# A change to a kernel

A Trainium2 kernel in raw Bass. Each change is traced through the code before it is run; then its result is given, and at the end why.

## The inputs

From the reference program:

~~~python
kernel_name = 'mk_early_fusion_d1_tok_img1024_r4_550f61'
~~~

The reference program's inputs, by name, type and shape:

~~~text
x: float32 [16, 3, 256, 256]
txt: float32 [16, 128, 256]
L0_tok_scharr: float32 [2, 1, 3, 3]
L0_attn_qkv_w: float32 [768, 256]
L0_attn_qkv_b: float32 [768]
L0_attn_proj_w: float32 [256, 256]
L0_attn_proj_b: float32 [256]
L0_ffn_gate_w: float32 [8, 256]
L0_ffn_gate_b: float32 [8]
L0_ffn_w1: float32 [8, 256, 352]
L0_ffn_b1: float32 [8, 352]
L0_ffn_w3: float32 [8, 256, 352]
L0_ffn_b3: float32 [8, 352]
L0_ffn_w2: float32 [8, 352, 256]
L0_ffn_b2: float32 [8, 256]
L0_ffn_sw1: float32 [256, 352]
L0_ffn_sb1: float32 [352]
L0_ffn_sw3: float32 [256, 352]
L0_ffn_sb3: float32 [352]
L0_ffn_sw2: float32 [352, 256]
L0_ffn_sb2: float32 [256]
~~~

## The kernel

This version passes the check below. Parts that the changes do not touch are left out, as marked.

~~~python
from contextlib import ExitStack
import concourse.bass as bass
from concourse import mybir
F32 = mybir.dt.float32
F16 = mybir.dt.float16
U32 = mybir.dt.uint32
I32 = mybir.dt.int32
ALU = mybir.AluOpType
ACT = mybir.ActivationFunctionType
AX = mybir.AxisListType.X
P = 128
IMG = 256
C = 256
KC = C // P
HEADS, HD = 16, 16
QUADS, G = 4, 4
WINDOW = 64
SCALE = HD ** -0.5
SPAN = P + WINDOW
# ... lines 20 to 34 left out
def program(nc, x, txt, scharr, qkv_w, qkv_b, proj_w, proj_b, gate_w, gate_b, w1, b1, w3, b3, w2, b2,
# ... lines 36 to 40 left out
    T = (IMG + txt.shape[1]) // P
    N = T * P
# ... lines 43 to 49 left out
    with ExitStack() as ctx:
        def sb(name, shape, dt=F32):
            return ctx.enter_context(nc.sbuf_tensor(name, shape, dt))
        ps = ctx.enter_context(nc.psum_tensor("ps", [P, 8, 512], F32))
        before = sb("before", [P, E, E])
# ... lines 55 to 59 left out
        bias1 = sb("bias1", [P, HC, EA])
        bias3 = sb("bias3", [P, HC, EA])
        one_v = sb("one_v", [P, 1])
        one_p = sb("one_p", [P, 64])
        one_a = sb("one_a", [P, 1])
        zero = sb("zero", [P, 1])
        eps = sb("eps", [P, 1])
        place = sb("place", [P, B * T, 2])
        dest = sb("dest", [P, B * T, 2], U32)
        wts = sb("wts", [P, B * T, 2])
        counts = sb("counts", [P, E], F16)
        padidx = sb("padidx", [P, 2, E], U32)
        zrow = sb("zrow", [P, C])
        tile_i = sb("tile_i", [P, E], I32)
        tile_f = sb("tile_f", [P, E])
        back = sb("back", [P, E])
        tile_cum = sb("tile_cum", [1, E])
        tile_red = sb("tile_red", [1, 4, NT])
        tile_tab = sb("tile_tab", [1, 2, NT], I32)
        w1_h = sb("w1_h", [P, EA, KC, HID], F16)
        w1_l = sb("w1_l", [P, EA, KC, HID], F16)
        w3_h = sb("w3_h", [P, EA, KC, HID], F16)
        w3_l = sb("w3_l", [P, EA, KC, HID], F16)
        w2_h = sb("w2_h", [P, EA, HC, C], F16)
        w2_l = sb("w2_l", [P, EA, HC, C], F16)
        with ExitStack() as pa:
            def sa(name, shape, dt=F32):
                return pa.enter_context(nc.sbuf_tensor(name, shape, dt))
            stage = sa("stage", [P, 2 * NW + HC * C])
# ... lines 89 to 95 stand in the diff
            filt = sa("filt", [P, 18])
            band_h = sa("band_h", [P, 6, P], F16)
            band_l = sa("band_l", [P, 6, P], F16)
            seam_w = sa("seam_w", [P, 2, P], F16)
            seam = sa("seam", [64, IMG], F16)
            seam_part = sa("seam_part", [P, 1])
            bq4 = sa("bq4", [P, 6])
            bv = sa("bv", [P, C])
            pb = sa("pb", [P, C])
            gb = sa("gb", [P, E])
            qkvT_h = sa("qkvT_h", [P, KC, 3 * C], F16)
            qkvT_l = sa("qkvT_l", [P, KC, 3 * C], F16)
            projT_h = sa("projT_h", [P, KC, C], F16)
            projT_l = sa("projT_l", [P, KC, C], F16)
            gateT_h = sa("gateT_h", [P, KC, E], F16)
            gateT_l = sa("gateT_l", [P, KC, E], F16)
            xin = sa("xin", [P, 2, 3, IMG])
            gray = xin[:, :, 0]
            gray_h = sa("gray_h", [P, 2, IMG + 2], F16)
            gray_l = sa("gray_l", [P, 2, IMG + 2], F16)
            ab = sa("ab", [P, 2, IMG])
            h = sa("h", [P, T, C])
            hp = sa("hp", [P, 2, T, C])
            stats = sa("stats", [P, 2, T, 6])
            mv = sa("mv", [P, 2, T, 2])
            std = sa("std", [P, 2, T])
            rstd = sa("rstd", [P, 2, T])
            xn1 = sa("xn1", [P, T, C])
            xT_h = sa("xT_h", [P, KC, N], F16)
# ... lines 125 to 133 left out
            prob = sa("prob", [P, 2, G, 512])
# ... lines 135 to 143 left out
            rs = sa("rs", [P, T, G])
# ... lines 145 to 147 left out
            h1 = sa("h1", [P, T, C])
            xn2 = sa("xn2", [P, 2, T, C])
# ... lines 150 to 189 left out
        s = {n: ctx.enter_context(nc.semaphore(n)) for n in (
            "consts", "consts2", "nat_in", "rb_in", "pads", "ones", "ident_h", "setup_t", "setup_h", "setup_l",
            "bias_done", "filt_done", "chain", "w_in", "w_hi", "w_lo",
            "x_in", "txt_in", "gsum", "gray", "gray_hi", "gray_lo", "seam", "conv", "absd", "edge", "hp", "var1", "std1", "rst1", "xn1", "xT", "xTh", "xTl",
            "qk", "q_ev", "vps", "vaug", "q_hi", "k_hi", "q_lo", "k_lo", "smax", "mx", "mxT", "aug", "st", "exp", "av",
            "rs", "ao", "aoT", "aoh", "aol", "pj", "h1", "var2", "std2", "rst2", "xn2", "xT2", "x2h", "x2l",
            "lg", "rmax", "lgs", "rexp", "chosen", "pos", "rt", "pp", "idx", "h1s", "h1_out", "x2_out", "scat",
# ... lines 197 to 239 left out
        def _(sp):
# ... lines 241 to 245 left out
            for dst, src in ((ident, k_ident), (shift, k_shift), (seam_sel, k_seam_sel), (seam_part, k_seam_part), (parity, k_parity), (mask_a, k_mask_a), (mask_t, k_mask_t),
                             (aug_l, k_aug_l), (aug_c, k_aug_c)):
                sp.dma_start(dst[:], src).then_inc(s["consts"], 16)
# ... lines 249 to 252 left out
            def load_txt(n):
                need(sp, s["hp"], n)
                need(sp, s["xn1"], n)
# ... lines 256 to 258 left out
            for dst, src in ((bv, row(qkv_b[2 * C:3 * C])), (pb, row(proj_b)), (sb2b, row(sb2)), (gb, row(gate_b))):
                sp.dma_start(dst[:, :], src.to_broadcast([P, src.shape[1]])).then_inc(s["consts2"], 16)
            for dst, src in ((before, k_before), (tri, k_tri), (ebase, k_ebase), (padbase, k_pad)):
                sp.dma_start(dst[:], src).then_inc(s["consts2"], 16)
            sp.wait_ge(s["pads"], 2)
            for dst, be, bs in ((rows_b1, b1, sb1), (rows_b3, b3, sb3)):
                f = dst[:, :, :].rearrange("e c p -> e (c p)")
# ... lines 266 to 279 left out
            def store(n):
                need(sp, s["h1s"], n + 1)
                sp.dma_start(h1_d[n], h1[:, :, :]).then_inc(s["h1_out"], 16)
                need(sp, s["x2l"], n + 1)
                sp.dma_start(x2_d[n], x2[:, :, :, :]).then_inc(s["x2_out"], 16)
            def body(i, par, back1, back2, last):
# ... lines 286 to 338 left out
        def _(pe):
# ... lines 340 to 357 left out
            pe.wait_ge(s["ident_h"], 1)
            pe.wait_ge(s["consts2"], 16 * N_CONST2)
            def conv(n, f, filters=range(2)):
                pe.wait_ge(s["gray_lo"], n + 1)
                pe.wait_ge(s["seam"], 128 * n + 128)
                for q in filters:
                    o = ps[:, FB + f, q * IMG:(q + 1) * IMG]
                    for dx in range(3):
                        i = 3 * q + dx
                        nc.tensor.matmul(o, band_h[:, i, :], gray_h[:, f, dx:dx + IMG], start=dx == 0, stop=False)
                        nc.tensor.matmul(o, band_h[:, i, :], gray_l[:, f, dx:dx + IMG], start=False, stop=False)
                        nc.tensor.matmul(o, band_l[:, i, :], gray_h[:, f, dx:dx + IMG], start=False, stop=False)
                    r = slice(32 * f, 32 * f + 12)
                    last = nc.tensor.matmul(o, seam_w[r, q, :], seam[r, :],
                                            start=False, stop=True)
                if q == 1:
                    last.then_inc(s["conv"], 1)
            def turn_rows(src, sem):
                for k in range(KC):
                    for t in range(T):
                        last = nc.tensor.transpose(ps[:, FB + k, t * P:(t + 1) * P], src[:, t, k * P:(k + 1) * P], ident[:, :])
# ... lines 379 to 381 left out
                    w = slice(c * P, (c + 1) * P)
                    last = mm3(ps[:, FB + (c < 2), 0:N], qkvT_h[:, k, w], qkvT_l[:, k, w], xT_h[:, k, :], xT_l[:, k, :],
                               k == 0, k == KC - 1)
                last.then_inc(s["qk"], 1)
            def by_rows(lh, ll, rh, rl, sem, tiles=range(T)):
                for t in tiles:
                    for k in range(KC):
                        r = slice(t * P, (t + 1) * P)
                        last = mm3(ps[:, FB + t // 2, (t % 2) * C:(t % 2 + 1) * C], lh[:, k, r], ll[:, k, r],
                                   rh[:, k], rl[:, k], k == 0, k == KC - 1)
                if t == T - 1:
                    last.then_inc(sem, 1)
            def smax(n, par, q):
                need(pe, s["exp"], 16 * n + 4 * q)
                c, pr = q // 2, q % 2
                cols = [(t, 0 if t == 0 else t * P - WINDOW, (t + 1) * P, 0 if t == 0 else P + (t - 1) * SPAN) for t in range(T)]
                for t, lo, hi, at in cols:
                    for g in range(G):
                        r = slice(32 * g, 32 * g + 32)
                        nc.tensor.matmul(ps[:, g, at:at + hi - lo], q_h[r, par, pr, c, t * P:(t + 1) * P], k_h[r, par, c, lo:hi],
                                         start=t == 0, stop=False, skip_group_check=True)
                for g in range(G):
                    for t, lo, hi, at in cols:
                        last = nc.tensor.matmul(ps[:, g, at:at + hi - lo], ident_h[:, :], mask_a[:, head_of(q, g), SPAN - hi + lo:],
                                                start=False, stop=True, skip_group_check=True)
                last.then_inc(s["smax"], 1)
            def max_turn(n, q):
                pe.wait_ge(s["mx"], 4 * n + q + 1)
# ... lines 410 to 419 stand in the diff
                for step in range(4):
                    for g in range(G):
                        r = slice(32 * g, 32 * g + 32)
                        kk, qq = ((k_h[r, par, c, km], q_h[r, par, pr, c, qn]), (k_h[r, par, c, km], q_l[r, par, pr, c, qn]),
                                  (k_l[r, par, c, km], q_h[r, par, pr, c, qn]), (aug_l[r, j, q, :], aug_r[r, qn]))[step]
                        ins = nc.tensor.matmul(ps[:, g, at:at + w], kk, qq, start=False, stop=step == 3, skip_group_check=True)
# ... lines 426 to 434 stand in the diff
                    need(pe, s["ao"], 4 * n + q - 1)
                if t == 0:
                    pe.wait_ge(s["exp"], 16 * n + 4 * q + g + 1)
                hh = head_of(q, g)
                o = ps[:, 4 + q % 2, (t * G + g) * (HD + 1):(t * G + g + 1) * (HD + 1)]
                last = nc.tensor.matmul(o, prob[:, q % 2, g, t * SPAN:t * SPAN + P], v_aug[:, par, t, hh, :], start=True, stop=True)
                if t > 0:
                    last = nc.tensor.matmul(o[0:WINDOW], prob[:, q % 2, g, (t - 1) * SPAN + P:t * SPAN],
                                            v_aug[:, par, t - 1, hh, :], start=False, stop=True, skip_group_check=True)
                if g == G - 1 and t == T - 1:
                    last.then_inc(s["av"], 1)
            def attend_half(n, par, q, half):
                for g in range(2 * half, 2 * half + 2):
                    for t in range(T):
                        attend(n, par, q, g, t)
            def gate(n):
                for t in range(T):
                    for k in range(KC):
                        r = slice(t * P, (t + 1) * P)
                        last = mm3(ps[:, FB + 1, C + t * E:C + (t + 1) * E], x2[:, 0, k, r], x2[:, 1, k, r], gateT_h[:, k, :], gateT_l[:, k, :],
                                   k == 0, k == KC - 1)
                last.then_inc(s["lg"], 1)
            def position(n):
                pe.wait_ge(s["chosen"], n + 1)
                need(pe, s["pp"], n)
                for t in range(T):
                    o = ps[:, FB + 1, N + t * E:N + (t + 1) * E]
                    nc.tensor.matmul(o, tri[:, 0, :], chosen[:, t, :], start=True, stop=False)
# ... lines 463 to 466 left out
            def front_x(n):
                pe.wait_ge(s["xn1"], n + 1)
                turn_rows(xn1, s["xT"])
            def value(tiles):
                by_rows(xT_h, xT_l, qkvT_h[:, :, 2 * C:], qkvT_l[:, :, 2 * C:], s["vps"], tiles)
            def tail_logits(n):
                pe.wait_ge(s["x2l"], n + 1)
                gate(n)
            conv(0, 0)
            conv(0, 1)
            pe.wait_ge(s["absd"], 2)
            front_x(0)
            pe.wait_ge(s["xTl"], 1)
            qk(0, 2)
            qk(0, 0)
            pe.wait_ge(s["k_lo"], 1)
            pe.wait_ge(s["q_ev"], 1)
            qk(0, 3)
            qk(0, 1)
            pe.wait_ge(s["q_lo"], 2)
            def body(i, par, back1, back2, last):
                smax(i, par, 0)
                if back1:
                    attend_half(i - 1, 1 - par, 3, 0)
                pe.wait_ge(s["k_lo"], 2 * i + 2)
                pe.wait_ge(s["q_ev"], 2 * i + 2)
                if back2:
                    tail_logits(i - 2)
                value(range(2))
                max_turn(i, 0)
                masks_and_first(i, par, 0)
                value(range(2, T))
# ... lines 499 to 508 stand in the diff
                smax(i, par, 1)
                attend_half(i, par, 0, 0)
                if not last:
                    conv(i + 1, 1, (1,))
                max_turn(i, 1)
                masks_and_first(i, par, 1)
                if not last:
                    pe.wait_ge(s["absd"], 2 * i + 4)
                if back2:
                    position(i - 2)
                if back1:
                    pe.wait_ge(s["ao"], 4 * i)
# ... lines 521 to 528 stand in the diff
                attend_half(i, par, 0, 1)
                pe.wait_ge(s["q_lo"], 4 * i + 4)
                smax(i, par, 2)
# ... lines 532 to 537 stand in the diff
                masks_and_first(i, par, 2)
                if not last:
                    pe.wait_ge(s["xTl"], i + 2)
                    qk(i + 1, 2)
                scores(i, par, 2, 1)
                scores(i, par, 2, 2)
                if not last:
                    qk(i + 1, 0)
                attend_half(i, par, 1, 1)
                smax(i, par, 3)
                attend_half(i, par, 2, 0)
                if not last:
                    pe.wait_ge(s["k_lo"], 2 * i + 3)
                    pe.wait_ge(s["q_ev"], 2 * i + 3)
                if back1:
                    pe.wait_ge(s["xn2"], i)
                    turn_rows(xn2[:, 1 - par], s["xT2"])
                max_turn(i, 3)
                masks_and_first(i, par, 3)
                if back1:
                    pe.wait_ge(s["x2l"], i)
                if not last:
                    qk(i + 1, 3)
                scores(i, par, 3, 1)
                scores(i, par, 3, 2)
                if not last:
                    qk(i + 1, 1)
                attend_half(i, par, 2, 1)
                if not last:
# ... lines 567 to 574 left out
            pe.wait_ge(s["pp"], B - 1)
# ... lines 576 to 578 left out
            pe.wait_ge(s["h1"], 2 * B)
            pe.wait_ge(s["xn2"], B)
            turn_rows(xn2[:, (B - 1) % 2], s["xT2"])
# ... lines 582 to 584 left out
            pe.wait_ge(s["pp"], B)
# ... lines 586 to 655 left out
        def _(act):
            act.wait_ge(s["consts"], 16 * N_CONST)
            act.wait_ge(s["ones"], 1)
            nc.scalar.copy(ident_h[:, :], ident[:, :]).then_inc(s["ident_h"], 1)
            act.wait_ge(s["setup_t"], 1)
            for j in range(8):
                for k in range(KC):
                    at = j * KC + k
                    dst = qkvT_h[:, k, j * P:(j + 1) * P] if j < 6 else projT_h[:, k, (j - 6) * P:(j - 5) * P]
                    nc.scalar.copy(dst, ps[:, at // 4, P * (at % 4):P * (at % 4 + 1)])
# ... lines 666 to 671 left out
            def edge_abs(n, f):
                act.wait_ge(s["conv"], 2 * n + f + 1)
                need(act, s["edge"], 2 * n + f)
                nc.scalar.activation(ab[:, :, :], ps[:, FB + f, :].rearrange("p (q w) -> p q w", q=2), ACT.Abs, scale=0.5).then_inc(s["absd"], 1)
            def root(n, k):
                act.wait_ge(s["var1" if k == 0 else "var2"], n + 1)
                nc.scalar.activation(std[:, k, :], mv[:, k, :, 1], ACT.Sqrt, bias=eps[:, :]).then_inc(s["std1" if k == 0 else "std2"], 1)
# ... lines 679 to 692 left out
            def softmax_exp(n, q):
                for g in range(G):
# ... lines 695 to 699 left out
                act.wait_ge(s["aoT"], n + 1)
                nc.scalar.copy(aoT_h[:, :, :], ps[:, FB:FB + 2, 0:N]).then_inc(s["aoh"], 1)
            def x2_high(n):
                act.wait_ge(s["xT2"], n + 1)
                need(act, s["x2_out"], 16 * n)
                nc.scalar.copy(x2[:, 0], ps[:, FB:FB + 2, 0:N]).then_inc(s["x2h"], 1)
            def gate_exp(n):
                act.wait_ge(s["lgs"], n + 1)
                nc.scalar.activation(rex[:, :, :], lgs[:, :, :], ACT.Exp).then_inc(s["rexp"], 1)
            def gray_high(n):
                act.wait_ge(s["gray"], n + 1)
                need(act, s["conv"], 2 * n)
                need(act, s["seam"], 128 * n)
                nc.scalar.copy(gray_h[:, :, 1:IMG + 1], gray).then_inc(s["gray_hi"], 1)
            gray_high(0)
            edge_abs(0, 0)
            edge_abs(0, 1)
            root(0, 0)
            gray_high(1)
            xt_high(0)
            qk_out(0, 0, 0)
            q_high(0, 0, 0)
            def body(i, par, back1, back2, last):
                qk_out(i, par, 1)
                q_high(i, par, 1)
                if back2:
                    gate_exp(i - 2)
                softmax_exp(i, 0)
                if not last:
                    edge_abs(i + 1, 0)
                    edge_abs(i + 1, 1)
                if back1:
                    ao_high(i - 1)
                if not last:
                    root(i + 1, 0)
                softmax_exp(i, 1)
                if not last:
                    xt_high(i + 1)
                if back1:
                    root(i - 1, 1)
                softmax_exp(i, 2)
                if not last:
                    qk_out(i + 1, 1 - par, 0)
                    q_high(i + 1, 1 - par, 0)
                if back1:
                    x2_high(i - 1)
                softmax_exp(i, 3)
                if after_next(i):
                    gray_high(i + 2)
            images(act, body)
            gate_exp(B - 2)
            ao_high(B - 1)
            root(B - 1, 1)
            x2_high(B - 1)
            gate_exp(B - 1)
            act.wait_ge(s["tab"], 1)
            def up_bias(n, par, c, e, width, nm):
                m = rows_of(c)
                o = (par + c) % 2
                act.wait_ge(s[nm + "up"], 6 * n + 2 * c + 1)
                need(act, s[nm + "prod"], 3 * n + c - 1)
                bias = bias3[0:m, c, e:e + 1] if isinstance(e, int) else bias3[0:m, c, bass.ds(e, 1)]
                nc.scalar.activation(u3[0:m, o, 0:width], ps[0:m, 2 * o, 0:width], ACT.Identity, bias=bias).then_inc(s[nm + "u3"], 1)
            def up_silu(n, par, c, width, nm):
                m = rows_of(c)
                o = (par + c) % 2
# ... lines 766 to 801 left out
        def _(dve):
# ... lines 803 to 835 left out
            nc.vector.tensor_tensor(band_l[:, :, :], band[:, :, :], band_h[:, :, :], ALU.subtract)
            link(nc.vector.tensor_copy(seam_w[:, :, :], seam_f[:, :, :]))
            link(nc.vector.tensor_scalar(seam_w[:, :, :], seam_w[:, :, :], seam_part[:, 0:1], None, ALU.mult))
            link(nc.vector.tensor_tensor(seam_w[:, :, :], seam_f[:, :, :], seam_w[:, :, :], ALU.subtract))
            nc.vector.memset(one_v[:, :], 1.0).then_inc(s["filt_done"], 1)
            dve.wait_ge(s["setup_h"], 1)
            dve.wait_ge(s["bias_done"], 3)
            for j in range(8):
                for k in range(KC):
                    at = j * KC + k
                    w = slice(j * P, (j + 1) * P) if j < 6 else slice((j - 6) * P, (j - 5) * P)
                    lo, hi = (qkvT_l, qkvT_h) if j < 6 else (projT_l, projT_h)
                    ins = nc.vector.tensor_tensor(lo[:, k, w], ps[:, at // 4, P * (at % 4):P * (at % 4 + 1)], hi[:, k, w], ALU.subtract)
            ins.then_inc(s["setup_l"], 1)
            nc.vector.tensor_tensor(gateT_l[:, :, :], ps[:, 4, 0:KC * P].rearrange("p (k n) -> p k n", k=KC)[:, :, 0:E], gateT_h[:, :, :],
                                    ALU.subtract).then_inc(s["setup_l"], 1)
            dve.wait_ge(s["consts2"], 16 * N_CONST2)
            def to_gray(n):
                dve.wait_ge(s["x_in"], 32 * n + 32)
                need(dve, s["gray_lo"], n)
                g = gray
                nc.vector.tensor_scalar(g, g, GRAY_W[0], None, ALU.mult).then_inc(s["gsum"], 1)
                dve.wait_ge(s["gsum"], 2 * n + 1)
                nc.vector.scalar_tensor_tensor(g, xin[:, :, 1], GRAY_W[1], g, ALU.mult, ALU.add).then_inc(s["gsum"], 1)
                dve.wait_ge(s["gsum"], 2 * n + 2)
                nc.vector.scalar_tensor_tensor(g, xin[:, :, 2], GRAY_W[2], g, ALU.mult, ALU.add).then_inc(s["gray"], 1)
            def edge_sum(n, f):
                dve.wait_ge(s["absd"], 2 * n + f + 1)
                if f == 0:
                    need(dve, s["hp"], n)
                nc.vector.tensor_tensor(h[:, f, :], ab[:, 0, :], ab[:, 1, :], ALU.add).then_inc(s["edge"], 1)
            def norm(n, k, src, dst, done):
                tag = str(k + 1)
                need(dve, s["var" + tag], n)
                for t in range(T):
                    ins = nc.vector.bn_stats(stats[:, k, t, :], src[:, t, :])
                ins.then_inc(s["stat" + tag], 1)
                dve.wait_ge(s["stat" + tag], n + 1)
                nc.vector.memset(one_v[:, :], 1.0)
                for t in range(T):
                    ins = nc.vector.bn_aggr(mv[:, k, t, :], stats[:, k, t, :])
                ins.then_inc(s["var" + tag], 1)
                dve.wait_ge(s["std" + tag], n + 1)
                nc.vector.reciprocal(rstd[:, k, :], std[:, k, :]).then_inc(s["rst" + tag], 1)
                dve.wait_ge(s["rst" + tag], n + 1)
                for t in range(T):
                    ins = nc.vector.tensor_scalar(dst[:, t, :], src[:, t, :], mv[:, k, t, 0:1], rstd[:, k, t:t + 1], ALU.subtract, ALU.mult)
                ins.then_inc(done, 1)
            def norm1(n):
                dve.wait_ge(s["edge"], 2 * n + 2)
                dve.wait_ge(s["txt_in"], 16 * n + 16)
                need(dve, s["xT"], n)
                norm(n, 0, h, xn1, s["xn1"])
            def xt_low(n):
                dve.wait_ge(s["xTh"], n + 1)
                nc.vector.tensor_tensor(xT_l[:, :, :], ps[:, FB:FB + 2, 0:N], xT_h[:, :, :], ALU.subtract).then_inc(s["xTl"], 1)
            def v_out(n, par):
                dve.wait_ge(s["vps"], n + 1)
                for k, (t0, t1) in enumerate(((0, 2), (2, T))):
                    nc.vector.tensor_tensor(v_aug[:, par, t0:t1, :, 0:HD], bank_tiles(k).rearrange("p t (h d) -> p t h d", h=HEADS),
                                            bv[:, :].rearrange("p (a h d) -> p a h d", a=1, h=HEADS).to_broadcast([P, t1 - t0, HEADS, HD]),
                                            ALU.add).then_inc(s["vaug"], 1)
            def q_low(n, par, c):
                dve.wait_ge(s["q_hi"], 4 * n + 2 * c + 2)
                for pr in range(2):
                    nc.vector.scalar_tensor_tensor(q_l[:, par, pr, c], qs[:, :], parity[:, pr:pr + 1], q_h[:, par, pr, c],
                                                   ALU.mult, ALU.subtract).then_inc(s["q_lo"], 1)
            def k_low(n, par, c):
                dve.wait_ge(s["k_hi"], 2 * n + c + 1)
                nc.vector.scalar_tensor_tensor(k_l[:, par, c, :], ps[:, FB, 0:N], bq4[:, 2 + c:3 + c], k_h[:, par, c, :],
                                               ALU.add, ALU.subtract).then_inc(s["k_lo"], 1)
            def row_max(n, q):
                dve.wait_ge(s["smax"], 4 * n + q + 1)
                need(dve, s["mxT"], 4 * n + q)
                for t in range(T):
                    at, w = (0, P) if t == 0 else (P + (t - 1) * SPAN, SPAN)
                    ins = nc.vector.tensor_reduce(mx[:, t, :].rearrange("p (g r) -> p g r", g=G)[:, :, 0], ps[:, 0:G, at:at + w], AX, ALU.max)
                ins.then_inc(s["mx"], 1)
            def augment(n, q):
                dve.wait_ge(s["mxT"], 4 * n + q + 1)
                need(dve, s["st"], 16 * n + 4 * q)
                nc.vector.tensor_tensor(aug_r[:, :], aug_c[:, :], ps[:, 0, 0:N], ALU.subtract).then_inc(s["aug"], 1)
            def normalise(n, q):
                dve.wait_ge(s["av"], 4 * n + q + 1)
                need(dve, s["aoT"], n)
                need(dve, s["ao"], 4 * n + q)
                o = ps[:, 4 + q % 2, 0:T * G * (HD + 1)].rearrange("p (t g d) -> p t g d", t=T, g=G)
                nc.vector.reciprocal(rs[:, :, :], o[:, :, :, HD]).then_inc(s["rs"], 1)
                dve.wait_ge(s["rs"], 4 * n + q + 1)
                dst = ao[:, :, :].rearrange("p t (c g r d) -> p c r t g d", c=2, g=G, r=2)[:, q // 2, q % 2]
                nc.vector.tensor_tensor(dst, o[:, :, :, 0:HD],
                                        rs[:, :, :].rearrange("p t (g a) -> p t g a", a=1).to_broadcast([P, T, G, HD]),
                                        ALU.mult).then_inc(s["ao"], 1)
            def ao_low(n):
                dve.wait_ge(s["aoh"], n + 1)
                nc.vector.tensor_tensor(aoT_l[:, :, :], ps[:, FB:FB + 2, 0:N], aoT_h[:, :, :], ALU.subtract).then_inc(s["aol"], 1)
            def residual(n, par):
                dve.wait_ge(s["pj"], n + 1)
                dve.wait_ge(s["hp"], n + 1)
                need(dve, s["h1_out"], 16 * n)
                for k, (t0, t1) in enumerate(((0, 2), (2, T))):
                    nc.vector.tensor_tensor(h1[:, t0:t1, :], bank_tiles(k), hp[:, par, t0:t1, :], ALU.add).then_inc(s["h1"], 1)
            def norm2(n, par):
                dve.wait_ge(s["h1"], 2 * n + 2)
                need(dve, s["scat"], 96 * n - 96)
                norm(n, 1, h1, xn2[:, par], s["xn2"])
            def x2_low(n):
                dve.wait_ge(s["x2h"], n + 1)
                nc.vector.tensor_tensor(x2[:, 1], ps[:, FB:FB + 2, 0:N], x2[:, 0], ALU.subtract).then_inc(s["x2l"], 1)
            RT = 12
            def per_tile(v, k):
                return v.rearrange("p (t a) -> p t a", a=1).to_broadcast([P, T, k])
            def route(n):
                k = [0]
                def then(ins):
                    k[0] += 1
                    ins.then_inc(s["rt"], 1)
                    dve.wait_ge(s["rt"], RT * n + k[0])
                dve.wait_ge(s["lg"], n + 1)
                lg = ps[:, FB + 1, C:C + T * E].rearrange("p (t e) -> p t e", t=T)
                then(nc.vector.tensor_reduce(rmax[:, :], lg, AX, ALU.max))
                nc.vector.tensor_tensor(lgs[:, :, :], lg, per_tile(rmax[:, :], E), ALU.subtract).then_inc(s["lgs"], 1)
                dve.wait_ge(s["rexp"], n + 1)
                then(nc.vector.tensor_reduce(rsum[:, :], rex[:, :, :], AX, ALU.add))
                then(nc.vector.reciprocal(rinv[:, :], rsum[:, :]))
                then(nc.vector.tensor_tensor(score[:, :, :], rex[:, :, :], per_tile(rinv[:, :], E), ALU.mult))
                then(nc.vector.tensor_tensor(biased[:, :, :], score[:, :, :], gb[:, :].rearrange("p (a e) -> p a e", a=1).to_broadcast([P, T, E]), ALU.add))
                for t in range(T):
                    bi = biased[:, t, :]
                    other = bi.rearrange("p (a e) -> p a e", a=1).to_broadcast([P, E, E])
                    own = bi.rearrange("p (e a) -> p e a", a=1).to_broadcast([P, E, E])
                    nc.vector.tensor_tensor(cmp1[:, t], other, own, ALU.is_gt)
                    ins = nc.vector.tensor_tensor(cmp2[:, t], other, own, ALU.is_equal)
                then(ins)
                then(nc.vector.tensor_tensor(cmp2[:, :, :, :], cmp2[:, :, :, :],
                                             before[:, :, :].rearrange("p (a e) f -> p a e f", a=1).to_broadcast([P, T, E, E]), ALU.mult))
                then(nc.vector.tensor_tensor(cmp1[:, :, :, :], cmp1[:, :, :, :], cmp2[:, :, :, :], ALU.add))
                then(nc.vector.tensor_reduce(rank[:, :, :], cmp1[:, :, :, :], AX, ALU.add))
                nc.vector.tensor_scalar(chosen[:, :, :], rank[:, :, :], 1.5, None, ALU.is_lt).then_inc(s["chosen"], 1)
                nc.vector.tensor_scalar(pick[:, :, 0, :], rank[:, :, :], 0.0, None, ALU.is_equal)
                then(nc.vector.tensor_scalar(pick[:, :, 1, :], rank[:, :, :], 1.0, None, ALU.is_equal))
                nc.vector.tensor_tensor(pickw[:, :, 0, :], pick[:, :, 0, :], score[:, :, :], ALU.mult)
                then(nc.vector.tensor_tensor(pickw[:, :, 1, :], pick[:, :, 1, :], score[:, :, :], ALU.mult))
                then(nc.vector.tensor_reduce(wts[:, bass.ds(n * T, T), :] if not isinstance(n, int) else wts[:, n * T:(n + 1) * T, :],
                                             pickw[:, :, :, :], AX, ALU.add))
                assert k[0] == RT
            PP = 4
            def places(n):
                k = [0]
                def then(ins):
                    k[0] += 1
                    ins.then_inc(s["idx"], 1)
                    dve.wait_ge(s["idx"], (PP + 1) * n + k[0])
                dve.wait_ge(s["pos"], n + 1)
                then(nc.vector.tensor_tensor(slot[:, :, :], ps[:, FB + 1, N:N + T * E].rearrange("p (t e) -> p t e", t=T),
                                             ebase[:, :].rearrange("p (a e) -> p a e", a=1).to_broadcast([P, T, E]), ALU.add))
                nc.vector.tensor_tensor(pickw[:, :, 0, :], pick[:, :, 0, :], slot[:, :, :], ALU.mult)
                nc.vector.tensor_tensor(pickw[:, :, 1, :], pick[:, :, 1, :], slot[:, :, :], ALU.mult)
                then(nc.vector.tensor_reduce(chosen_n[:, :], chosen[:, :, :].rearrange("p t e -> p e t"), AX, ALU.add))
                nc.vector.tensor_tensor(counts[:, :], counts[:, :], chosen_n[:, :], ALU.add).then_inc(s["pp"], 1)
                then(nc.vector.tensor_reduce(slot_f[:, :, :], pickw[:, :, :, :], AX, ALU.add))
                need(dve, s["scat"], 96 * n)
                then(nc.vector.tensor_copy(place[:, bass.ds(n * T, T), :] if not isinstance(n, int) else place[:, n * T:(n + 1) * T, :],
                                           slot_f[:, :, :]))
                nc.vector.tensor_copy(idx[:, :, :], slot_f[:, :, :]).then_inc(s["idx"], 1)
                assert k[0] == PP
            to_gray(0)
            edge_sum(0, 0)
            edge_sum(0, 1)
            norm1(0)
            to_gray(1)
            xt_low(0)
            k_low(0, 0, 0)
            q_low(0, 0, 0)
            def body(i, par, back1, back2, last):
                k_low(i, par, 1)
                if back1:
                    normalise(i - 1, 2)
# ... lines 1014 to 1022 stand in the diff
                    normalise(i - 1, 3)
                row_max(i, 1)
                augment(i, 1)
                if not last:
# ... lines 1027 to 1036 stand in the diff
                row_max(i, 2)
                augment(i, 2)
                if not last:
                    xt_low(i + 1)
                if back1:
                    norm2(i - 1, 1 - par)
                if not last:
                    k_low(i + 1, 1 - par, 0)
                normalise(i, 1)
                row_max(i, 3)
                augment(i, 3)
                if back1:
                    x2_low(i - 1)
                if not last:
                    q_low(i + 1, 1 - par, 0)
                if after_next(i):
                    to_gray(i + 2)
            images(dve, body)
            normalise(B - 1, 2)
            normalise(B - 1, 3)
            route(B - 2)
            places(B - 2)
            ao_low(B - 1)
            residual(B - 1, 1)
            norm2(B - 1, 1)
            x2_low(B - 1)
            route(B - 1)
            places(B - 1)
# ... lines 1065 to 1183 left out
        def _(pool):
# ... lines 1185 to 1190 left out
            def plus_bias(n, par):
                pool.wait_ge(s["edge"], 2 * n + 2)
                pool.wait_ge(s["txt_in"], 16 * n + 16)
                need(pool, s["h1"], 2 * n - 2)
                nc.gpsimd.tensor_tensor(hp[:, par], h[:, :, :], pb[:, :].rearrange("p (a c) -> p a c", a=1).to_broadcast([P, T, C]),
                                        ALU.add).then_inc(s["hp"], 1)
            def shared_bias(n):
                pool.wait_ge(s["xn2"], n + 1)
                nc.gpsimd.tensor_tensor(h1[:, :, :], h1[:, :, :], sb2b[:, :].rearrange("p (a c) -> p a c", a=1).to_broadcast([P, T, C]),
# ... lines 1200 to 1203 left out
            def scatter(n, par):
                pool.wait_ge(s["idx"], (PP_ + 1) * (n + 1))
                gate()
                for t in range(T):
                    for k in range(2):
                        nc.gpsimd.indirect_dma_start(out=xs_d, out_offset=bass.IndirectOffsetOnAxis(ap=idx[:, t, k:k + 1], axis=0),
                                                     in_=xn2[:, par, t, :], in_offset=None).then_inc(s["scat"], 16)
            def weights_in(e, nth):
# ... lines 1212 to 1216 left out
                for dst, src in ((d[:, 0:NW].rearrange("p (k n) -> p k n", k=KC), a1.rearrange("(k p) n -> p k n", p=P)),
# ... lines 1218 to 1220 left out
                    pool.dma_start(dst, src).then_inc(s["w_in"], 16)
            def weights_split(e, nth):
# ... lines 1223 to 1233 left out
                for hi, lo, src in parts:
                    nc.gpsimd.tensor_copy(hi.rearrange("p a n -> p (a n)"), src).then_inc(s["w_hi"], 1)
                pool.wait_ge(s["w_hi"], len(parts) * (nth + 1))
                gate()
                for hi, lo, src in parts:
                    ins = nc.gpsimd.tensor_tensor(lo.rearrange("p a n -> p (a n)"), src, hi.rearrange("p a n -> p (a n)"), ALU.subtract)
                ins.then_inc(s["w_lo"], 4)
            PP_ = 4
            def body(i, par, back1, back2, last, e):
                if back2:
# ... lines 1244 to 1274 left out
            for z in range(2):
                for e in range(E):
                    nc.gpsimd.indirect_dma_start(out=xs_d, out_offset=bass.IndirectOffsetOnAxis(ap=padidx[:, z, e:e + 1], axis=0),
# ... lines 1278 to 1287 left out
            def gather(n, par):
# ... lines 1289 to 1292 left out
                for t in range(T):
                    for k in range(2):
                        nc.gpsimd.indirect_dma_start(out=yg[:, par, t, k, :], out_offset=None, in_=ys_d,
                                                     in_offset=bass.IndirectOffsetOnAxis(ap=idxc[:, par, t, k:k + 1], axis=0)
                                                     ).then_inc(s[f"g{par}"], 16)
            gather(0, 0)
            def body_c(n, par, last):
                if not last:
                    gather(n + 1, 1 - par)
            pairs(pool, B, body_c)
_INS = ['x', 'txt', 'L0_tok_scharr', 'L0_attn_qkv_w', 'L0_attn_qkv_b', 'L0_attn_proj_w', 'L0_attn_proj_b',
        'L0_ffn_gate_w', 'L0_ffn_gate_b', 'L0_ffn_w1', 'L0_ffn_b1', 'L0_ffn_w3', 'L0_ffn_b3', 'L0_ffn_w2', 'L0_ffn_b2',
        'L0_ffn_sw1', 'L0_ffn_sb1', 'L0_ffn_sw3', 'L0_ffn_sb3', 'L0_ffn_sw2', 'L0_ffn_sb2']
def shape_constants(B, T, E):
    import numpy as np
    heads, window, p = HEADS, WINDOW, P
    i = np.arange(p)
    eye = np.eye(p, dtype=np.float32)
    shift = np.zeros((p, 3, p), np.float32)
    for dy in range(3):
        shift[:, dy, :] = (i[:, None] == i[None, :] + dy - 1)
    seam_sel = np.zeros((p, 6, p), np.float32)
    seam_part = np.zeros((p, 1), np.float32)
    for f in range(2):
        for a in range(2):
            for b in range(2):
                for dx in range(3):
                    seam_sel[32 * f + 6 * a + 3 * b + dx, 3 * f + dx, 0 if f else p - 1] = 1
                    seam_part[32 * f + 6 * a + 3 * b + dx, 0] = b
    base = 2.0 ** (-2.0 ** (-(np.log2(heads) - 3)))
    slopes = (np.float64(base) ** np.arange(1, heads + 1, dtype=np.float32)).astype(np.float32).astype(np.float64)
    off = -30000.0
    n, m = i[:, None], np.arange(-window, p)[None, :]
    ok = (m <= n) & (n - m < window)
# ... lines 1327 to 1333 stand in the diff
            a = v.astype(np.float16)
            out.append(a)
            v = v - a.astype(np.float64)
        return out
    aug_l = np.zeros((p, T, QUADS, p), np.float16)
    aug_c = np.zeros((p, T * p), np.float16)
    for g in range(G):
        r = 32 * g
        aug_c[r + 1:r + 4] = 1
        aug_c[r + 4:r + 7] = np.arange(T * p)
        for q in range(QUADS):
            sl = slopes[head_of(q, g)]
            aug_l[r, :, q, :] = 1
            for t in range(T):
                for j, a in enumerate(parts(sl * (t * p + i))):
                    aug_l[r + 1 + j, t, q] = a
                for j, a in enumerate(parts(-sl * np.ones(1))):
                    aug_l[r + 4 + j, t, q] = a
    par = ((i[:, None] // HD) % 2 == np.arange(2)[None, :]).astype(np.float32)
    before = np.broadcast_to((np.arange(E)[None, :] < np.arange(E)[:, None]).astype(np.float32), (p, E, E)).copy()
    tri = np.ones((p, 2, p), np.float16)
    tri[:, 0, :] = i[:, None] < i[None, :]
    region = B * T * p + TW
    ebase = np.broadcast_to(np.arange(E, dtype=np.float32) * region, (p, E)).copy()
    pad = (ebase[:, None, :] + i[:, None, None] + p * np.arange(2)[None, :, None]).astype(np.float32)
    nt = tile_count(B * T * p, E)
    tile = np.broadcast_to(np.arange(nt, dtype=np.float32)[None, :, None], (1, nt, E)).copy()
    return [("ident", eye), ("shift", shift), ("seam_sel", seam_sel), ("seam_part", seam_part), ("mask_a", mask_a), ("mask_t", mask_t), ("aug_l", aug_l),
            ("aug_c", aug_c), ("parity", par), ("before", before), ("tri", tri), ("ebase", ebase), ("pad", pad), ("tile", tile)]
# ... lines 1363 to 1379 left out
~~~

## The check

Each version is built for the chip and then run in the instruction-level simulator with its race detector on. The run must end, and the outputs must be finite and agree with the reference within bounds. A version can fail by a data race, a semaphore race, a deadlock, NaN or inf, wrong values, a read of memory that it has not written, or a refusal by the build. The simulator fills memory that was never written with NaN and refuses most reads of bytes that still belong to an earlier tile.

## Change 1, to the kernel above

~~~diff
--- before.py
+++ after.py
@@ -89,7 +89,7 @@
             nat = stage[:, 0:8 * C].rearrange("p (j c) -> p j c", c=C)
             ident_h = sa("ident_h", [P, P], F16)
             mask_a = sa("mask_a", [P, HEADS, SPAN], F16)
-            mask_t = sa("mask_t", [P, 512], F16)
+            mask_t = sa("mask_t", [P, SPAN], F16)
             aug_l = sa("aug_l", [P, T, QUADS, P], F16)
             aug_c = sa("aug_c", [P, N], F16)
             parity = sa("parity", [P, 2])
@@ -410,10 +410,15 @@
                 for t in range(T):
                     last = nc.tensor.transpose(ps[:, 0, t * P:(t + 1) * P], mx[:, t, :], ident[:, :])
                 last.then_inc(s["mxT"], 1)
-            def masks(heads):
+            def masks(heads, tiles):
                 for g in heads:
-                    nc.tensor.matmul(ps[:, g, :], ident_h[:, :], mask_t[:, :], start=True, stop=False, skip_group_check=True)
+                    for j in tiles:
+                        w = min(SPAN, N - j * P)
+                        nc.tensor.matmul(ps[:, g, j * SPAN:j * SPAN + w], ident_h[:, :], mask_t[:, 0:w], start=j == 0, stop=False,
+                                         skip_group_check=True)
             def scores(n, par, q, j):
+                if 0 < j < T - 1:
+                    masks(range(G), (j,))
                 c, pr = q // 2, q % 2
                 w = min(SPAN, N - j * P)
                 km, qn, at = slice(j * P, (j + 1) * P), slice(j * P, j * P + w), j * SPAN
@@ -426,9 +431,9 @@
                         if j == T - 1 and step == 3:
                             ins.then_inc(s["st"], 1)
             def masks_and_first(n, par, q):
-                masks(range(1, G))
+                masks(range(1, G), (0, T - 1))
                 pe.wait_ge(s["aug"], 4 * n + q + 1)
-                masks(range(1))
+                masks(range(1), (0, T - 1))
                 scores(n, par, q, 0)
             def attend(n, par, q, g, t):
                 if g == 0 and t == 0:
@@ -499,10 +504,11 @@
                 scores(i, par, 0, 1)
                 scores(i, par, 0, 2)
                 pe.wait_ge(s["vaug"], 2 * i + 2)
+                if not last:
+                    conv(i + 1, 0)
                 if back2:
                     pe.wait_ge(s["lgs"], i - 1)
                 if not last:
-                    conv(i + 1, 0)
                     conv(i + 1, 1, (0,))
                 if back1:
                     attend_half(i - 1, 1 - par, 3, 1)
@@ -521,8 +527,6 @@
                     turn_rows(ao, s["aoT"])
                 scores(i, par, 1, 1)
                 scores(i, par, 1, 2)
-                if back2:
-                    pe.wait_ge(s["pp"], i - 1)
                 if back1:
                     pe.wait_ge(s["aol"], i)
                     by_rows(aoT_h, aoT_l, projT_h, projT_l, s["pj"])
@@ -532,6 +536,8 @@
                 attend_half(i, par, 1, 0)
                 if back1:
                     pe.wait_ge(s["h1"], 2 * i)
+                if back2:
+                    pe.wait_ge(s["pp"], i - 1)
                 if not last:
                     front_x(i + 1)
                 max_turn(i, 2)
@@ -1014,9 +1020,9 @@
                 row_max(i, 0)
                 augment(i, 0)
                 v_out(i, par)
+                q_low(i, par, 1)
                 if back2:
                     route(i - 2)
-                q_low(i, par, 1)
                 if not last:
                     edge_sum(i + 1, 0)
                 if back1:
@@ -1027,10 +1033,10 @@
                     edge_sum(i + 1, 1)
                 if back1:
                     ao_low(i - 1)
+                if not last:
+                    norm1(i + 1)
                 if back2:
                     places(i - 2)
-                if not last:
-                    norm1(i + 1)
                 if back1:
                     residual(i - 1, 1 - par)
                 normalise(i, 0)
@@ -1327,7 +1333,6 @@
     mask_a = np.where(ok[:, None, :], slopes[None, :, None] * (m - n)[:, None, :], off).astype(np.float16)
     m, n = i[:, None], np.arange(p + window)[None, :]
     mask_t = np.where((m <= n) & (n - m < window), 0.0, off).astype(np.float16)
-    mask_t = np.concatenate([mask_t[:, :min(SPAN, T * p - j * p)] for j in range(T)], axis=1)
     def parts(v):
         out = []
         for _ in range(3):
~~~

### Trace

1. The hunks, in order.
- H1: `mask_t` shrinks from [P, 512] to [P, SPAN] = [128, 192] fp16.
- H2: `masks` takes a tile list and writes `ps[:, g, j*SPAN : j*SPAN+w]` with `start=j == 0`. `scores` adds `masks(range(G), (j,))` for the middle tile. Banks 0 to 3.
- H3: `masks_and_first` masks tiles (0, T-1), heads 1 to 3 before the `aug` wait, head 0 after it.
- H4: PE issues `conv(i + 1, 0)` (bank FB) before the `lgs` wait.
- H5, H6: PE's `wait_ge(s["pp"], i - 1)` moves from before `by_rows(... s["pj"])` to before `front_x(i + 1)`. Bank FB+1.
- H7: DVE `q_low(i, par, 1)` moves before `route(i - 2)`.
- H8: DVE `norm1(i + 1)` moves before `places(i - 2)`.
- H9: the host `mask_t` is no longer concatenated.

2. Sizes. The body calls `scores` for j = 0, 1, 2 and `st` fires at `j == T - 1`, so T = 3 and N = 384. The old widths 192 + 192 + 128 = 512 match the old `mask_t`. The definition of FB is left out; banks 0 to 3 hold scores and 4, 5 hold `av`, so with 8 banks FB, FB+1 can only be 6, 7.

3. H1, H9: do shapes agree? `n = np.arange(p + window)` gives [128, 192], equal to the new tile. Slices `mask_t[:, 0:w]` with w = 192, 192, 128 are the pieces of the old concatenation. Space shrinks.

4. H2, H3: do the written-bits still give mask plus scores? The Trainium skill, PSUM — Partial Sum Buffer, states that a starting matmul clears the bits of the whole bank on the quadrants it writes, and that a non-starting one overwrites where bits are clear and adds where they are set. For bank g: j = 0 starts, clears the bank on all 128 partitions, writes columns 0:192. j = 2 without start overwrites 384:512. `scores(…, 0)` adds into 0:192. In `scores(…, 1)` the mask overwrites 192:384, whose bits are clear, and the four steps add. `scores(…, 2)` has no mask call (`0 < 2 < 2` is false) and adds onto 384:512. Between these calls `value`, `position`, `turn_rows` and `qk` write banks 6 and 7 only. The sums equal the old ones.

5. Is the late middle mask ordered after DVE's reads? `row_max` reads banks 0 to 3 before `mx`, which `max_turn` waits for. `augment` reads `ps[:, 0, 0:N]` before `aug`, waited for in `masks_and_first`, earlier on PE than `scores(…, 1)`. The new neighbours are PE matmuls, which complete in program order. ACT's `softmax_exp` body is left out; the `st` increments stay on the last matmuls at j = 2, after every mask.

6. H4: may `conv(i + 1, 0)` run before `lgs`? It writes `ps[:, FB + 0, …]`, bank 6. `lgs` follows `route`'s reads of `ps[:, FB + 1, C:C + T*E]`, bank 7. The last reader of bank 6 is `v_out`, covered by `wait_ge(s["vaug"], 2*i + 2)` just above. `conv(i + 1, 1, (0,))`, into bank 7, still follows the `lgs` wait. Its own waits on `gray_lo` and `seam` are for image i+1, produced from `to_gray(i + 1)` in the previous trip.

7. H7: `q_low` waits `q_hi >= 4i + 4` from ACT's `q_high(i, par, 1)`, first in ACT's body. `route` waits `lg` and `rexp`; ACT's `gate_exp` follows `q_high` and needs `lgs`. With `q_low` first, ACT reaches `q_high` without needing `route`. No cycle forms, and `q_low` touches `qs`, `q_h`, `q_l`, none shared with `route`.

8. H8: can `norm1(i + 1)` before `places` lock up? It waits `edge`, `txt_in`, `xT >= i + 1` (from `front_x(i)`, the previous trip) and `std1` from `root(i + 1, 0)`. ACT reaches that root after `ao_high(i - 1)`, which needs `aoT` from PE's `turn_rows(ao)`, issued before either place of the `pp` wait. DVE then runs `places`, `residual`; PE waits `h1`, `pp` after `pj`. At i = 2: `pos` = 1 is raised, `places(0)` raises `pp` to 1, `residual(1)` raises `h1` to 4. Every wait can be met. `need(dve, s["scat"], 96*n)` in `places` comes after the `pp` increment, as before.

9. H5, H6: what did the `pp` wait guard? `position(n)` writes `o = ps[:, FB + 1, N + t*E : N + (t+1)*E]`, bank 7 from column 384. `places(n)` waits `pos` and reads `ps[:, FB + 1, N:N + T*E]` into `slot`, then raises `pp` a few instructions later. `by_rows` writes `ps[:, FB + t // 2, (t % 2)*C : (t % 2 + 1)*C]`: t = 0 bank 6 columns 0:256, t = 1 bank 6 columns 256:512, t = 2 bank 7 columns 0:256. The bytes are disjoint from 384 onward, but the bank is the same and both cover all 128 partitions. The Trainium skill, PSUM — Partial Sum Buffer, states that a TensorE write and a VectorE read on one bank and quadrant collide even at disjoint columns, and that guarding goes by bank.

10. Does another wait order the `slot` read against the t = 2 projection? At i = 2, PE after `position(0)`: wait `ao >= 8`, `turn_rows(ao)`, `scores`, wait `aol >= 2`, `by_rows`. `aol` = 2 comes from `ao_low(1)`, which on DVE stands before `norm1(3)` and `places(0)`. So PE is released before the read is even issued. In the other direction `places(0)` waits only `pos >= 1`; `norm1(3)` waits `edge`, `txt_in`, `xT`, `var1`, `stat1`, `std1`, `rst1`. `std1` comes from ACT's root, which follows waits on `aoT`, raised before `by_rows`. The first DVE wait on `pj` is in `residual(1)`, after `places(0)`. Nothing orders the write to bank 7 with the read of bank 7. The same holds for each later trip with `back2`; trips 0 and 1 have no `places`.

11. Is the case like an unguarded pair that already passes? `turn_rows(ao)` writes bank 7 columns 0:384 after `position` in both versions, but `places` follows `ao_low`, which waits `aoh`, which follows `aoT`; that pair is ordered. `turn_rows(xn2)` and `front_x` follow the `pp` wait. The projection is the one pair left open. Its `start` clears bank 7's bits but not data, so the `slot` values would survive in a serial simulation.

12. Weighing. Steps 3 to 8 close. Step 10 leaves PE's projection write to bank 7 and DVE's `slot` read of bank 7 without any semaphore chain, from trip 2 on, on every schedule. The old wait before `by_rows` was the line that ordered them. Wrong values are not expected from the bytes alone, and no deadlock was found. The remaining doubt is whether the detector compares by bank rather than by byte; the Trainium skill does not say. The forecast is a PSUM bank conflict reported as a data race.

Verdict before the run: it fails with a data race (chance of passing: 14 in 100).

### Result

The version failed with a data race.

~~~text
PsumBankConflict: PSUM bank conflict (core 0): DVE READ(ps) and the earlier PE WRITE(ps) both use PSUM bank 7, partitions 0-31, and nothing orders them: the earlier instruction is PE instruction #1450 and engine DVE is only synchronized with PE instructions through #1396.
Prior Instruction I-2115 :  PE Matmult out=[dt.float32@ps_set+3584:[[4096, 128], [1, 256]]] in=[dt.float16@projT_h_set+256:[[512, 128], [1, 256]], dt.float16@aoT_l_set+640:[[768, 128], [1, 128]]] start_tensor_calc=False stop_tensor_calc=True tile_size=(128, 128) tile_position=(0, 0)  update:S[pj]++1
Current Instruction I-7731 : DVE TensorTensor wait:S[pos]>=R[DVE_tmp_7564] out=[dt.float32@slot_set:[[24, 128], [1, 24]]] in=[dt.float32@ps_set+3968:[[4096, 128], [1, 24]], dt.float32@ebase_set:[[8, 128], [0, 3], [1, 8]]] op=AluOpType.add  update:S[idx]++1
~~~

## Trying a fix

Step 10 found it. PE #1450, I-2115, which updates `pj`, is the t = 2 projection at offset 3584, bank 7; DVE I-7731 reads offset 3968 of that bank into `slot`. The `pp` wait must precede only that tile, since tiles 0 and 1 write bank 6.

~~~diff
--- before.py
+++ after.py
@@ -530,5 +530,9 @@
                 if back1:
                     pe.wait_ge(s["aol"], i)
-                    by_rows(aoT_h, aoT_l, projT_h, projT_l, s["pj"])
+                    by_rows(aoT_h, aoT_l, projT_h, projT_l, s["pj"], range(2))
+                if back2:
+                    pe.wait_ge(s["pp"], i - 1)
+                if back1:
+                    by_rows(aoT_h, aoT_l, projT_h, projT_l, s["pj"], range(2, T))
                 attend_half(i, par, 0, 1)
                 pe.wait_ge(s["q_lo"], 4 * i + 4)
@@ -537,6 +541,4 @@
                 if back1:
                     pe.wait_ge(s["h1"], 2 * i)
-                if back2:
-                    pe.wait_ge(s["pp"], i - 1)
                 if not last:
                     front_x(i + 1)
~~~

`pp` follows the completed `slot` read, so the bank 7 projection and the later `front_x` come after it. `pj` still rises once, at t = 2. `places` needs `pos`, and `norm1` needs `std1`, whose PE inputs are issued before the new wait, so no cycle appears. The remaining risk is a second fault in left-out Pool or SP code, exposed by the moved `norm1` or `conv`; it looks small. Chance of passing: 87 in 100.

The patched version passed the check.

The run confirms that ordering the t = 2 projection after `pp` closes the conflict, and that the added wait brings no deadlock; the patched version was not run on a chip. The patch cures the fault and keeps tiles 0 and 1 ahead of the wait. It gives up starting tile 2, and the PE work behind it, before `pp`. Putting `places(i - 2)` before `ao_low(i - 1)` would order this pair, but it gives up hunk H8 and opens another pair: `turn_rows(ao)` also writes bank 7 after `position(i - 2)`, and the `aoh` wait in `ao_low` would no longer stand before the `slot` read (not run).

## Why change 1 failed

The deciding rule comes from the Trainium skill, PSUM — Partial Sum Buffer: two engines on one bank and quadrant must be ordered, whatever the columns. Before the change, the `pp` wait ahead of the whole projection ordered them. By that page a chip is harmed whenever the two overlap: it raises a collision error and the read can return wrong values, here scatter positions (not run).

The trace in hindsight. Steps 9 and 10 decided it, and both hold.

Three side remarks are false, none affecting the outcome. Step 7 calls `q_high(i, par, 1)` "first in ACT's body"; it is second, after `qk_out(i, par, 1)`. Step 6 places `to_gray(i + 1)` "in the previous trip"; for i = 0, `to_gray(1)` runs before the loop. Step 8 likewise places `front_x(i)` in "the previous trip"; for i = 0, `front_x(0)` runs before the loop.

Step 2 inferred FB = 6 from a left-out definition, and the message confirms it. Steps 5 and 6 rested on the left-out `softmax_exp` body and `bank_tiles`; steps 8 and 10 on the left-out `images`. The doubt of step 12 is settled: the detector compares by bank. The patched version passed with the other hunks in place, which agrees with steps 3 to 8 finding no fault in them, though no run tested any of those hunks alone.

To carry over. When a TensorE wait is moved later, list every TensorE write it now no longer precedes and compare PSUM banks and quadrants, not columns, with the reads and writes that the semaphore signals as finished. Each pair of accesses by two engines that shares a bank and quadrant needs some other chain that orders it.
